# A change to a kernel

A Trainium2 kernel in raw Bass. Each change is traced through the code before it is run; then its result is given, and at the end why.

## The inputs

The reference program's inputs, by name, type and shape:

~~~text
x: float32 [32, 128, 128]
ctx_768: float32 [32, 128, 96]
mask_BxS_bk0: bool [32, 128]
L0_xattn_Wq: float32 [128, 128]
L0_xattn_Wkv: float32 [256, 96]
L0_ffn_router_w: float32 [128, 8]
L0_ffn_router_b: float32 [8]
L0_ffn_w1: float32 [8, 128, 256]
L0_ffn_b1: float32 [8, 256]
L0_ffn_w2: float32 [8, 256, 128]
L0_ffn_b2: float32 [8, 128]
L1_xattn_w_q: float32 [128, 1024]
L1_xattn_w_k: float32 [96, 1024]
L1_xattn_w_v: float32 [96, 1024]
L1_xattn_w_out: float32 [1024, 128]
L1_xattn_b_out: float32 [128]
L1_ffn_w_router: float32 [16, 128]
L1_ffn_gate_up_proj: float32 [16, 128, 512]
L1_ffn_down_proj: float32 [16, 256, 128]
L1_ffn_w_gate: float32 [256, 128]
L1_ffn_w_up: float32 [256, 128]
L1_ffn_w_down: float32 [128, 256]
~~~

## The kernel

This version passes the check below. Parts that the changes do not touch are left out, as marked.

~~~python
import numpy as np
import concourse.bass as bass
from concourse import mybir
from contextlib import ExitStack
F32 = mybir.dt.float32
BF16 = mybir.dt.bfloat16
I32 = mybir.dt.int32
U8 = mybir.dt.uint8
ALU = mybir.AluOpType
ACT = mybir.ActivationFunctionType
AX = mybir.AxisListType
NB = 32
P = 128
DM = 128
DC = 96
NH = 16
QH = 4
NQ = NH // QH
D0, D1 = 8, 64
NCH = NH * D1 // P
E0, F0, CAP = 8, 256, 1280
E1, F1 = 16, 256
EPS = 1e-5
LAST = NB - 1
def need(eng, sem, value):
    if isinstance(value, int) and value <= 0:
        return
    eng.wait_ge(sem, value)
def over_batches(eng, body):
    for b in range(-2, 3):
        body((b + 1) // 2, b - 2 * ((b + 1) // 2))
    with eng.Fori(1, NB // 2 - 2) as i:
        body(i, 1)
        body(i, 2)
    for b in range(NB - 3, NB + 2):
        body((b - 1) // 2, 2 - b % 2)
def inside(b):
    return not isinstance(b, int) or 0 <= b <= LAST
FILLS = (
    ((("q", 1), ("k", 1)), (("v", 1),), (), (("xT", 2),)),
    ((("q0", 1), ("k0", 1)), (("q1", 1), ("k1", 1)), (("v0", 1), ("oT0", -1)), (("v1", 1), ("oT1", -1), ("xT", 2))),
)
def number_fills(layer):
    numbers = {}
    for b in range(-2, NB + 2):
        for step in FILLS[layer]:
            for name, ahead in step:
                if 0 <= b + ahead <= LAST:
                    numbers[b, name] = len(numbers)
    return numbers
NUMBERS = (number_fills(0), number_fills(1))
def fill_of(layer, i, off, name):
    if isinstance(i, int):
        f = NUMBERS[layer][2 * i + off, name]
        return f % 2, f // 2
    per = sum(len(step) for step in FILLS[layer])
    f = NUMBERS[layer][2 + off, name]
    return f % 2, f // 2 + per * (i - 1)
def fill0(i, off, name):
    return fill_of(0, i, off, name)
def fill1(i, off, name):
    return fill_of(1, i, off, name)
NT0, PER = E0 * CAP // (2 * P), CAP // (2 * P)
NT1 = NB + E1
ZROW = E0 * CAP
RING = 8
ZR = 4
R0, R1 = 5, 4
LAG0, LAG1 = R0 + 3, R1 + 3
def over_pairs(eng, body):
    for i in range(2):
        body(i, 0)
        body(i, 1)
    with eng.Fori(2, NB // 2) as i:
        body(i, 0)
        body(i, 1)
    body(NB // 2, 0)
    body(NB // 2, 1)
def over_tiles0(eng, body, drain=2):
    for j in range(2 * PER):
        body(0, j)
    with eng.Fori(1, E0 // 2) as i:
        for j in range(2 * PER):
            body(i, j)
    for j in range(drain):
        body(E0 // 2, j)
def over_tiles1(eng, body, drain=2):
    for i in range(2):
        for u in range(R1):
            body(i, u)
    with eng.Fori(2, NT1 // R1) as i:
        for u in range(R1):
            body(i, u)
    for u in range(drain):
        body(NT1 // R1 + u // R1, u % R1)
def within(t, n):
    return not isinstance(t, int) or 0 <= t < n
def build(nc, a, out, stage=9):
    ctx = ExitStack()
    with ctx:
        def sb(name, shape, dt=F32):
            return ctx.enter_context(nc.sbuf_tensor(name, shape, dt))
        def sem(name):
            return ctx.enter_context(nc.semaphore(name))
# ... lines 105 to 118 left out
        wv0 = sb("wv0", [DC, DM])
        wq1 = sb("wq1", [DM, NH * D1])
        wk1 = sb("wk1", [DC, NH * D1])
        wv1 = sb("wv1", [DC, NH * D1])
        wo1 = sb("wo1", [P, NCH, DM])
        bo1 = sb("bo1", [P, DM])
        xn = [sb(f"xn{p}", [P, DM]) for p in range(2)]
        xnT = [sb(f"xnT{p}", [DM, P]) for p in range(2)]
        ctxT = [sb(f"ctxT{p}", [DC, P]) for p in range(2)]
        qpads = sb("qpads", [P, 2 * NH, P])
        qpad = [qpads[:, p * NH:(p + 1) * NH, :] for p in range(2)]
        kTs = sb("kTs", [P, 2 * NCH, P])
        kT = [kTs[:, p * NCH:(p + 1) * NCH, :] for p in range(2)]
        qT = [sb(f"qT{p}", [P, P]) for p in range(2)]
        qpadb = [sb(f"qpadb{p}", [P, NH, P], BF16) for p in range(2)]
        kTb = [sb(f"kTb{p}", [P, NCH, P], BF16) for p in range(2)]
        va0 = [[sb(f"va0{p}{n}", [P, NH, D0 + 1], BF16) for n in "hl"] for p in range(2)]
        va1 = [[sb(f"va1{p}{n}", [P, NH, D1 + 1], BF16) for n in "hl"] for p in range(2)]
        cm = [sb(f"cm{p}", [P, QH], BF16) for p in range(2)]
        cT = [sb(f"cT{p}", [QH, P], BF16) for p in range(2)]
        pT = [sb(f"pT{p}", [P, QH, P]) for p in range(2)]
        ph = [sb(f"ph{g}", [P, QH, P], BF16) for g in range(NQ)]
        pl = [sb(f"pl{g}", [P, QH, P], BF16) for g in range(NQ)]
        rden = sb("rden", [P, QH])
        o0 = sb("o0", [P, NH, D0])
        o1s = sb("o1s", [P, 2 * NH, D1])
        o1 = [o1s[:, p * NH:(p + 1) * NH, :] for p in range(2)]
        oT = sb("oT", [P, NCH, P])
        ysum = sb("ysum", [P, DM])
        xna = qpads
        tri = sb("tri", [P, P], BF16)
        ones = sb("ones", [P, P], BF16)
        rw = [sb("rw0", [DM, E0]), sb("rw1", [DM, E1])]
        rb0 = sb("rb0", [P, E0])
        rev = sb("rev", [P, E1])
        base0 = sb("base0", [P, E0])
        k128 = sb("k128", [P, NB])
        tiota = sb("tiota", [1, NT1])
        reset = sb("reset", [P, E1, NB])
        RT = [P, E1, NB]
        lg, pr, wk, oh1, oh2, rk = [sb(n, RT) for n in ("lg", "pr", "wk", "oh1", "oh2", "rk")]
        selb = sb("selb", RT, BF16)
        triw = wk[:, 0:P // NB, :].rearrange("p e b -> p (e b)")
        selw = rk[0:QH, :, :].rearrange("p e b -> p (e b)").rearrange("p (h n) -> p h n", h=QH)
        v1, v2, v3, v4 = [sb(n, [P, NB]) for n in ("v1", "v2", "v3", "v4")]
        wt = [sb(f"wt{k}", [P, NB]) for k in range(2)]
# ... lines 165 to 181 left out
        gu = sb("gu", [DM, E1, 2 * F1])
        dn = sb("dn", [P, E1, 2, DM])
        hid = [sb(f"hid{p}", [P, F1]) for p in range(2)]
        wgu = sb("wgu", [DM, 2 * F1])
        wdn = sb("wdn", [P, 2, DM])
        buf0 = nc.dram_tensor("buf0", (ZROW, DM), F32, kind="Internal").ap()
        eo0 = nc.dram_tensor("eo0", (ZROW + P, DM), F32, kind="Internal").ap()
        buf1 = nc.dram_tensor("buf1", (NT1 * P, DM), F32, kind="Internal").ap()
        eo1 = nc.dram_tensor("eo1", (NT1 * P, DM), F32, kind="Internal").ap()
        bank = [ctx.enter_context(nc.psum_tensor(f"bank{n}", [P, 512], F32)) for n in range(7)]
        cbank = ctx.enter_context(nc.psum_tensor("cbank", [P, 1024], BF16))
        s_bank, st_bank, pj_bank, o_bank = bank[0:2], bank[2:4], bank[4:6], bank[6]
        loaded = sem("loaded")
        masked = sem("masked")
        stat_done = sem("stat_done")
        ln_step = sem("ln_step")
        rstd_done = sem("rstd_done")
        const_done = sem("const_done")
        stored = sem("stored")
        zeroed = sem("zeroed")
        zset = sem("zset")
        rt = sem("rt")
        exp_in, exp_out = sem("exp_in"), sem("exp_out")
        sel_ready, rank_ready = sem("sel_ready"), sem("rank_ready")
        slots_ready = sem("slots_ready")
# ... lines 207 to 234 left out
        class Layer:
            def __init__(self, n):
# ... lines 237 to 243 left out
                self.qpad_done = sem(f"qpad_done{n}")
                self.cast_done = sem(f"cast_done{n}")
                self.kcast_done = sem(f"kcast_done{n}")
                self.vh_done = sem(f"vh_done{n}")
                self.ph_done = sem(f"ph_done{n}")
                self.pl_done = sem(f"pl_done{n}")
                self.c_full = sem(f"c_full{n}")
                self.c_free = sem(f"c_free{n}")
                self.st_full = sem(f"st_full{n}")
                self.exp_done = sem(f"exp_done{n}")
                self.pv_full = sem(f"pv_full{n}")
                self.rden_done = sem(f"rden_done{n}")
                self.pv_free = sem(f"pv_free{n}")
                self.y_full = sem(f"y_full{n}")
                self.y_free = sem(f"y_free{n}")
                self.x_done = sem(f"x_done{n}")
        L0, L1 = Layer(0), Layer(1)
        NZERO = -(-ZROW // (ZR * P)) + -(-NT1 // ZR) + 1
        with nc.Block() as block:
            NLOAD = 16 * 28
            @block.sync
            def _(sp):
                sp.dma_start(x[:, :, :], a["x"]).then_inc(loaded, 16)
                for dst, name in ((ident, "ident"), (selw, "sel"), (hmask, "hmask"), (mask8, "mask"),
                                  (mhalf, "mhalf"), (wq0, "wq0"), (wk0, "wk0"), (wv0, "wv0"),
# ... lines 269 to 272 left out
                    sp.dma_start(dst[(slice(None),) * len(dst.shape)], a[name]).then_inc(loaded, 16)
                def attention(L, fill, lastv):
                    def body(i, off):
                        b = 2 * i + off
                        if isinstance(b, int) and b < -1 or not inside(b + 1):
                            return
                        at = (b + 1) * P
                        if not isinstance(at, int):
                            at = sp.snap(at)
                        if inside(b - 1):
                            bk, k = fill(i, off - 2, lastv)
                            need(sp, L.pj_full[bk], k + 1)
                        sp.dma_start(ctxT[(off + 1) % 2][:, :], a["ctxT"][:, bass.ds(at, P)])\
                            .then_inc(L.ctx_in[(off + 1) % 2], 16)
                    over_batches(sp, body)
# ... lines 288 to 325 left out
                    def body(i, u):
                        t, us = R1 * i + u, (u - LAG1) % R1
                        if within(t, NT1):
                            need(sp, M1.xt_full, t - R1 + 1)
                            sp.dma_start(xs[u][:, 0, :], buf1[bass.ds(t * P, P), :]).then_inc(M1.xs_in[u], 16)
                        if within(t - LAG1, NT1):
                            sp.wait_ge(M1.y_evac, t - LAG1 + 1)
                            sp.dma_start(eo1[bass.ds((t - LAG1) * P, P), :], ysb[us][:, 0, :]).then_inc(M1.y_out[us], 16)
                    over_tiles1(sp, body, LAG1)
                if stage == 0:
                    sp.wait_ge(L0.x_done, NB)
                elif stage == 1:
                    sp.wait_ge(g_used, 2 * NB)
                elif stage == 2:
                    sp.wait_ge(L1.x_done, NB)
                else:
                    sp.wait_ge(g_used, 3 * NB)
# ... lines 343 to 345 left out
            def _(pool):
                for p in range(2):
                    for part in range(2):
                        nc.gpsimd.memset(va0[p][part][:, :, D0:D0 + 1], 1.0 - part).then_inc(const_done, 1)
                        nc.gpsimd.memset(va1[p][part][:, :, D1:D1 + 1], 1.0 - part).then_inc(const_done, 1)
                pool.wait_ge(loaded, NLOAD)
# ... lines 352 to 359 left out
                    def step(ins):
                        steps[0] += 1
                        ins.then_inc(ln_step, 1)
                        pool.wait_ge(ln_step, 9 * (n - 1) + steps[0])
# ... lines 364 to 377 left out
                def attention(L, fill, layer):
                    def body(i, off):
                        b = 2 * i + off
                        for g in range(NQ):
                            Q = NQ * b + g
                            if inside(b):
                                pool.wait_ge(L.exp_done, Q + 1)
                                pool.wait_ge(L.ph_done, Q + 1)
                                need(pool, L.pv_full, Q - 3)
                                nc.gpsimd.tensor_tensor(pl[g][:, :, :], pT[g % 2][:, :, :], ph[g][:, :, :],
                                                        ALU.subtract).then_inc(L.pl_done, 1)
                    over_batches(pool, body)
                attention(L0, fill0, 0)
                def keep_tokens(M):
                    def body(i, u):
                        b = 2 * i + u
                        if within(b, NB):
                            pool.wait_ge(M.xr_ready, b + 1)
                            nc.gpsimd.tensor_copy(xna[:, b, :], xn[u][:, :]).then_inc(M.xr_copied, 1)
                    over_pairs(pool, body)
                def scatter(M, ks, buf, bound):
                    for b in range(NB):
                        for k in ks:
                            nc.gpsimd.indirect_dma_start(
                                out=buf[:, :], out_offset=bass.IndirectOffsetOnAxis(ap=slot[k][:, b:b + 1], axis=0),
                                in_=xna[:, b, :], in_offset=None, bounds_check=bound, oob_is_err=False)\
                                .then_inc(M.scattered, 16)
                def gather(n0, ks, src):
                    n = n0
                    for b in range(NB):
                        for k in ks:
                            if n >= RING:
                                pool.wait_ge(g_used, n - RING + 1)
                            nc.gpsimd.indirect_dma_start(
                                out=gb[n % RING][:, :], out_offset=None, in_=src[:, :],
                                in_offset=bass.IndirectOffsetOnAxis(ap=slot[k][:, b:b + 1], axis=0))\
                                .then_inc(g_in[n % RING], 16)
                            n += 1
# ... lines 416 to 441 left out
            def _(pe):
                pe.wait_ge(loaded, NLOAD)
                pe.wait_ge(const_done, 12)
                def shifted(Q, g, j, last):
                    return nc.tensor.matmul(st_bank[g % 2][:, j * P:(j + 1) * P], sel[:, j, :], cT[g % 2][:, :],
                                            start=False, stop=last)
                def attention(L, fill, layer):
                    D = (D0, D1)[layer]
                    va = (va0, va1)[layer]
                    def evacuated(i, off, name):
                        bk, k = fill(i, off, name)
                        pe.wait_ge(L.pj_free[bk], k + 1)
                    def project(i, off, name, ahead):
                        b, p = 2 * i + off + ahead, (off + ahead) % 2
                        if not inside(b):
                            return
                        bk, k = fill(i, off, name)
                        need(pe, L.pj_free[bk], k)
                        ps = pj_bank[bk]
                        what, half = name[0], int(name[-1] == "1")
                        if name == "xT":
                            pe.wait_ge(L.xn_ready, b + 1)
                            last = nc.tensor.transpose(ps[:, 0:P], xn[p][:, :], ident[:, :])
                        elif what == "o":
                            pe.wait_ge(L.pv_free, NQ * b + 2 * half + 2)
                            for c in range(4):
                                last = nc.tensor.transpose(ps[:, c * P:(c + 1) * P],
                                                           o1[p][:, 8 * half + 2 * c:8 * half + 2 * c + 2, :], ident[:, :])
                        else:
                            if name in ("q", "q0"):
                                evacuated(i, off - 1, "xT")
                            if name in ("k", "k0"):
                                pe.wait_ge(L.ctx_in[p], 16 * (i + (off + 1) // 2 + 1))
                            if layer == 0 and what == "v":
                                last = nc.tensor.matmul(ps[:, 0:P], ctxT[p][:, :], wv0[:, :], start=True, stop=True)
                            elif what == "v":
                                last = nc.tensor.matmul(ps[:, :], ctxT[p][:, :], wv1[:, 512 * half:512 * (half + 1)],
                                                        start=True, stop=True)
                            else:
                                w = ((wq0, wk0), (wq1, wk1))[layer][what == "k"]
                                rhs = xnT[p] if what == "q" else ctxT[p]
                                for c in range(4 if layer else 1):
                                    n = 4 * half + c
                                    last = nc.tensor.matmul(ps[:, c * P:(c + 1) * P], w[:, n * P:(n + 1) * P],
                                                            rhs[:, :], start=True, stop=True)
                        last.then_inc(L.pj_full[bk], 1)
                    def body(i, off):
                        b = 2 * i + off
                        p, pn = off % 2, (off + 1) % 2
                        for g in range(NQ):
                            Q = NQ * b + g
# ... lines 493 to 495 left out
                            st = st_bank[g % 2]
                            if inside(b):
                                need(pe, L.exp_done, Q - 1)
                                if layer == 0:
                                    need(pe, L.ph_done, Q - 1)
                                    nc.tensor.matmul(st[:, :], kT[p][:, 0, :], qpad[p][:, QH * g:QH * (g + 1), :],
                                                     start=True, stop=False)
                                else:
# ... lines 504 to 519 left out
                            ps_ = p if g < 2 else pn
                            if inside(bs):
                                if layer == 0:
                                    pe.wait_ge(L.cast_done, NQ * bs + gs + 1)
                                    if gs == 0:
                                        pe.wait_ge(L.kcast_done, bs + 1)
                                elif gs % 2 == 0:
                                    pe.wait_ge(L.cast_done, 4 * bs + gs + 2)
                                need(pe, L.max_done, Q + 1)
                                for j in range(QH):
                                    h = QH * gs + j
                                    last = nc.tensor.matmul(s_bank[g % 2][:, j * P:(j + 1) * P], qpadb[ps_][:, h, :],
                                                            kTb[ps_][:, h // 2 if layer else 0, :], start=True, stop=True)
                                last.then_inc(L.s_full, 1)
                            for name, ahead in fills[1:]:
                                project(i, off, name, ahead)
                            if layer == 1 and g == 0 and inside(b - 2):
                                evacuated(i, off - 1, "oT1")
                                pe.wait_ge(L.pv_free, NQ * (b - 1) + (2 if inside(b - 1) else 0))
                                for c in range(NCH):
                                    last = nc.tensor.matmul(o_bank[:, 0:DM], oT[:, c, :], wo1[:, c, :],
                                                            start=(c == 0), stop=(c == NCH - 1))
                                last.then_inc(L.y_full, 1)
                            bo, go = b + (g - 2) // NQ, (g - 2) % NQ
                            po = p if g > 1 else pn
                            if inside(bo):
                                pe.wait_ge(L.pl_done, Q - 1)
                                if go == 0:
                                    evacuated(i, off - 1, "v" if layer == 0 else "v1")
                                need(pe, L.pv_free, Q - 2)
                                if layer == 1 and g == 0:
                                    need(pe, L.y_free, b - 1)
                                for j in range(QH):
                                    for n, (pp, part) in enumerate(((ph, 0), (ph, 1), (pl, 0), (pl, 1))):
                                        last = nc.tensor.matmul(o_bank[:, j * (D + 1):(j + 1) * (D + 1)],
                                                                pp[go][:, j, :], va[po][part][:, QH * go + j, :],
                                                                start=(n == 0), stop=(n == 3))
                                last.then_inc(L.pv_full, 1)
                    over_batches(pe, body)
                attention(L0, fill0, 0)
                def route(M, n):
                    E = (E0, E1)[n]
                    def transposed(b, u):
                        pe.wait_ge(M.xr_ready, b + 1)
                        need(pe, M.t_evac, b - 1)
                        nc.tensor.transpose(pj_bank[u][:, 0:P], xn[u][:, :], ident[:, :]).then_inc(M.t_full, 1)
                    def logits(b, u):
                        pe.wait_ge(M.t_evac, b + 1)
                        if n == 1:
                            need(pe, M.sh_done, b - 1)
                            for c in range(4):
                                nc.tensor.matmul(s_bank[u][:, c * P:(c + 1) * P], wgu[:, c * P:(c + 1) * P],
                                                 xnT[u][:, :], start=True, stop=True)
                        nc.tensor.matmul(o_bank[:, bass.ds(b * E, E)], xnT[u][:, :], rw[n][:, :],
                                         start=True, stop=True).then_inc(M.lg_done, 1)
                    def shared(b, u):
                        pe.wait_ge(M.sh_done, b + 1)
                        need(pe, M.sy_done, b - 1)
                        for c in range(2):
                            last = nc.tensor.matmul(st_bank[u][:, 0:DM], hT[u][:, c, 0:P], wdn[:, c, :],
                                                    start=(c == 0), stop=(c == 1))
                        last.then_inc(M.sy_full, 1)
                    def body(i, u):
                        b = 2 * i + u
                        if within(b, NB):
                            transposed(b, u)
                        if within(b - 1, NB):
                            logits(b - 1, 1 - u)
                        if n == 1 and within(b - 2, NB):
                            shared(b - 2, u)
                    over_pairs(pe, body)
                def ranks(n):
                    cols = (E0, E1)[n] * NB
                    flat = selb[:, 0:(E0, E1)[n], :].rearrange("p e b -> p (e b)")
                    pe.wait_ge(sel_ready, n + 1)
                    nc.tensor.matmul(s_bank[0][:, 0:cols], tri[:, :], flat, start=True, stop=True)
                    nc.tensor.matmul(s_bank[1][:, 0:cols], ones[:, :], flat, start=True, stop=True)\
                        .then_inc(rank_ready, 1)
# ... lines 598 to 634 left out
                if stage >= 3:
# ... lines 636 to 640 left out
                    def expert_of(u):
                        return pe.snap((now[u] if u >= 0 else before[u + R1]), min_val=0, max_val=E1 - 1)
                    def body(i, u):
# ... lines 644 to 650 left out
                        if within(t, NT1):
                            pe.wait_ge(M1.xs_in[u], 16 * (i + 1))
                            need(pe, M1.xt_evac, t - 1)
                            nc.tensor.transpose(pj_bank[q][:, 0:P], xs[u][:, 0, :], ident[:, :]).then_inc(M1.xt_full, 1)
                        if within(t - 1, NT1):
                            e = expert_of(u - 1)
# ... lines 657 to 660 left out
                        if within(t - 2, NT1):
                            pe.wait_ge(M1.h_done, t - 1)
                            need(pe, M1.ht_evac, t - 3)
                            for f in range(2):
                                last = nc.tensor.transpose(st_bank[q][:, f * P:(f + 1) * P], hid[q][:, f * P:(f + 1) * P],
                                                           ident[:, :])
                            last.then_inc(M1.ht_full, 1)
                        if within(t - 3, NT1):
# ... lines 669 to 671 left out
                            for f in range(2):
                                last = nc.tensor.matmul(o_bank[:, 0:DM], hT[1 - q][:, f, 0:P],
                                                        dn[:, bass.ds(e, 1), f, :].squeeze(1),
                                                        start=(f == 0), stop=(f == 1))
# ... lines 676 to 678 left out
            def _(act):
                def attention(L, fill, layer):
                    D = (D0, D1)[layer]
                    def take(i, off, name, ahead):
                        b, p = 2 * i + off + ahead, (off + ahead) % 2
                        if not inside(b):
                            return
                        bk, k = fill(i, off, name)
                        act.wait_ge(L.pj_full[bk], k + 1)
                        ps, what, half = pj_bank[bk], name[0], int(name[-1] == "1")
                        if name == "xT":
                            if inside(b - 2):
                                bq, kq = fill(i, off - 1, ("q", "q1")[layer])
                                need(act, L.pj_full[bq], kq + 1)
                            nc.scalar.copy(xnT[p][:, :], ps[:, 0:P]).then_inc(L.pj_free[bk], 1)
                        elif name == "q":
                            need(act, L.qpad_done, NQ * (b - 1))
                            nc.scalar.copy(qT[p][:, :], ps[:, 0:P]).then_inc(L.pj_free[bk], 1)
                        elif what == "q":
                            need(act, L.st_full, NQ * (b - 1))
                            for r in range(2):
                                rows = slice(D1 * r, D1 * (r + 1))
                                dst = qpad[p][rows, :, :].rearrange("p (c r) n -> p c r n", r=2)
                                last = nc.scalar.copy(dst[:, 4 * half:4 * half + 4, r, :],
                                                      ps[rows, :].rearrange("p (c n) -> p c n", c=4))
                            last.then_inc(L.pj_free[bk], 1)
                        elif what == "k":
                            need(act, L.st_full, NQ * (b - 1))
                            n = 4 if layer else 1
                            nc.scalar.copy(kT[p][:, 4 * half:4 * half + n, :], ps[:, 0:n * P])\
                                .then_inc(L.pj_free[bk], 1)
                        elif what == "v":
                            need(act, L.pv_full, NQ * (b - 1))
                            n = NH // 2 if layer else NH
                            nc.scalar.copy((va0, va1)[layer][p][0][:, n * half:n * half + n, 0:D],
                                           ps[:, 0:n * D].rearrange("p (h d) -> p h d", d=D)).then_inc(L.vh_done, 1)
                        else:
                            need(act, L.y_full, b)
                            nc.scalar.copy(oT[:, 4 * half:4 * half + 4, :], ps[:, :]).then_inc(L.pj_free[bk], 1)
                    def body(i, off):
                        b = 2 * i + off
                        pn = (off + 1) % 2
                        for g in range(NQ):
                            Q = NQ * b + g
# ... lines 723 to 725 left out
                            if inside(b + (g + 1) // NQ):
                                act.wait_ge(L.c_full, Q + 2)
                                need(act, L.st_full, Q)
                                nc.scalar.copy(cT[(g + 1) % 2][:, :], cbank[0:QH, 0:P]).then_inc(L.c_free, 1)
                            if inside(b):
                                act.wait_ge(L.st_full, Q + 1)
# ... lines 732 to 738 left out
                            if layer == 0:
                                bq, gq = (b, 3) if g == 0 else (b + 1, g - 1)
                                pq = off % 2 if g == 0 else pn
                                if inside(bq):
                                    act.wait_ge(L.qpad_done, NQ * bq + gq + 1)
                                    need(act, L.s_full, NQ * (bq - 2) + gq + 1)
                                    hs = slice(QH * gq, QH * gq + QH)
# ... lines 746 to 751 left out
                    def body(i, u):
                        b = 2 * i + u
                        if within(b, NB):
                            act.wait_ge(M.t_full, b + 1)
                            need(act, M.lg_done, b - 1)
                            nc.scalar.copy(xnT[u][:, :], pj_bank[u][:, 0:P]).then_inc(M.t_evac, 1)
                        if n == 1 and within(b - 1, NB):
                            act.wait_ge(M.lg_done, b)
                            need(act, M.sh_done, b - 2)
                            nc.scalar.activation(sg[1 - u][:, :, :], s_bank[1 - u][:, 0:2 * P], ACT.Silu)\
                                .then_inc(M.sg_done, 1)
# ... lines 763 to 806 left out
            def _(dve):
                dve.wait_ge(loaded, NLOAD)
                def stat(b):
                    nc.vector.bn_stats(stats[:, b, :], x[:, b, :]).then_inc(stat_done, 1)
                with dve.Fori(0, NB) as b:
                    stat(b)
                dve.wait_ge(rstd_done, 1)
                dve.wait_ge(masked, 1)
                nc.vector.tensor_tensor(rstd[:, :], rstd[:, :], mask[:, :], ALU.mult).then_inc(masked, 1)
                dve.wait_ge(masked, 2)
                def attention(L, fill, layer):
                    D = (D0, D1)[layer]
                    def normed(b, p):
                        nc.vector.tensor_scalar(xn[p][:, :], x[:, b, :], mean[:, bass.ds(b, 1)], rstd[:, bass.ds(b, 1)],
                                                ALU.subtract, ALU.mult).then_inc(L.xn_ready, 1)
                    def evacuated(i, off, name):
                        bk, k = fill(i, off, name)
                        dve.wait_ge(L.pj_free[bk], k + 1)
                    def low_values(i, off, name, ahead):
                        b, p = 2 * i + off + ahead, (off + ahead) % 2
                        if not inside(b):
                            return
                        bk, k = fill(i, off, name)
                        n = 2 if layer else 1
                        half, nh = int(name == "v1"), NH // n
                        va = (va0, va1)[layer][p]
                        dve.wait_ge(L.vh_done, n * b + half + 1)
                        need(dve, L.pv_full, NQ * (b - 1))
                        nc.vector.tensor_tensor(va[1][:, nh * half:nh * half + nh, 0:D],
                                                pj_bank[bk][:, 0:nh * D].rearrange("p (h d) -> p h d", d=D),
                                                va[0][:, nh * half:nh * half + nh, 0:D], ALU.subtract)\
                            .then_inc(L.pj_free[bk], 1)
                    def body(i, off):
                        b = 2 * i + off
                        p, pn = off % 2, (off + 1) % 2
                        for g in range(NQ):
                            Q = NQ * b + g
                            if layer == 0:
                                bq, gq = (b, 3) if g == 0 else (b + 1, g - 1)
                                pq = p if g == 0 else pn
                                if inside(bq):
                                    if gq == 0:
                                        evacuated(i, off, "q")
                                        evacuated(i, off, "k")
                                        need(dve, L.s_full, NQ * b)
                                        nc.vector.tensor_copy(kTb[pn][:, 0, :], kT[pn][:, 0, :])\
                                            .then_inc(L.kcast_done, 1)
                                    need(dve, L.st_full, NQ * (bq - 2) + gq + 1)
                                    hs = slice(QH * gq, QH * gq + QH)
                                    nc.vector.tensor_tensor(qpad[pq][:, hs, :],
                                                            qT[pq][:, :].unsqueeze(1).broadcast_to([P, QH, P]),
                                                            hmask[:, hs].unsqueeze(2).broadcast_to([P, QH, P]),
                                                            ALU.mult).then_inc(L.qpad_done, 1)
                            elif g < 2 and inside(b + 1):
                                need(dve, L.s_full, NQ * b)
                                hs, cs = slice(8 * g, 8 * g + 8), slice(4 * g, 4 * g + 4)
                                evacuated(i, off, f"q{g}")
                                nc.vector.tensor_copy(qpadb[pn][:, hs, :], qpad[pn][:, hs, :]).then_inc(L.cast_done, 1)
                                evacuated(i, off, f"k{g}")
                                nc.vector.tensor_copy(kTb[pn][:, cs, :], kT[pn][:, cs, :]).then_inc(L.cast_done, 1)
                            if g == 2 and inside(b + 2):
                                if inside(b):
                                    bx, kx = fill(i, off - 2, "xT")
                                    need(dve, L.pj_full[bx], kx + 1)
                                normed(b + 2, p)
                            for name, ahead in FILLS[layer][g]:
                                if name[0] == "v":
                                    low_values(i, off, name, ahead)
                            if layer == 1 and inside(b):
                                dve.wait_ge(L.exp_done, Q + 1)
                                need(dve, L.pv_full, Q - 3)
                                nc.vector.tensor_copy(ph[g][:, :, :], pT[g % 2][:, :, :]).then_inc(L.ph_done, 1)
                            if inside(b + (g + 2) // NQ):
                                dve.wait_ge(L.s_full, Q + 3)
                                need(dve, L.c_full, Q + 1)
                                nc.vector.reduce_max(cm[g % 2][:, :], s_bank[g % 2][:, :].rearrange("p (h k) -> p h k", h=QH),
                                                     AX.X).then_inc(L.max_done, 1)
                            if layer == 1 and g == 0 and inside(b - 2):
                                dve.wait_ge(L.y_full, b - 1)
                                nc.vector.tensor_tensor(ysum[:, :], o_bank[:, 0:DM], bo1[:, :], ALU.add)\
                                    .then_inc(L.y_free, 1)
                                dve.wait_ge(L.y_free, b - 1)
                                nc.vector.tensor_tensor(x[:, b - 2, :], x[:, b - 2, :], ysum[:, :], ALU.add)\
                                    .then_inc(L.x_done, 1)
                                dve.wait_ge(L.x_done, b - 1)
                                stat(b - 2)
                            bo, go = b + (g - 2) // NQ, (g - 2) % NQ
                            po = p if g > 1 else pn
                            if inside(bo):
                                dve.wait_ge(L.pv_full, Q - 1)
                                ov = o_bank[:, 0:QH * (D + 1)].rearrange("p (h d) -> p h d", d=D + 1)
                                nc.vector.reciprocal(rden[:, :], ov[:, :, D]).then_inc(L.rden_done, 1)
                                dve.wait_ge(L.rden_done, Q - 1)
                                o = o0 if layer == 0 else o1[po]
                                nc.vector.tensor_tensor(o[:, QH * go:QH * (go + 1), :], ov[:, :, 0:D],
                                                        rden[:, :].unsqueeze(2).broadcast_to([P, QH, D]), ALU.mult)\
                                    .then_inc(L.pv_free, 1)
                            if layer == 0 and inside(bo) and go == NQ - 1:
                                dve.wait_ge(L.pv_free, Q - 1)
                                nc.vector.tensor_tensor(x[:, bo, :], x[:, bo, :],
                                                        o0[:, :, :].rearrange("p h d -> p (h d)"), ALU.add)\
                                    .then_inc(L.x_done, 1)
                                dve.wait_ge(L.x_done, bo + 1)
                                stat(bo)
                    over_batches(dve, body)
                attention(L0, fill0, 0)
                chain = [0]
                def link(ins):
                    chain[0] += 1
                    ins.then_inc(rt, 1)
                    dve.wait_ge(rt, chain[0])
                def route(M, n, base):
                    dve.wait_ge(rstd_done, base)
                    def body(i, u):
                        b = 2 * i + u
                        if within(b, NB):
                            need(dve, M.t_full, b - 1)
                            need(dve, M.xr_copied, b - 1)
                            nc.vector.tensor_scalar(xn[u][:, :], x[:, b, :], mean[:, bass.ds(b, 1)],
                                                    rstd[:, bass.ds(b, 1)], ALU.subtract, ALU.mult)\
                                .then_inc(M.xr_ready, 1)
                            if n == 1:
                                nc.vector.tensor_scalar(xna[:, b, :], x[:, b, :], mean[:, bass.ds(b, 1)],
                                                        rstd[:, bass.ds(b, 1)], ALU.subtract, ALU.mult)\
                                    .then_inc(M.xr_copied, 1)
                        if n == 1 and within(b - 1, NB):
                            dve.wait_ge(M.sg_done, b)
                            need(dve, M.sy_full, b - 2)
                            nc.vector.tensor_tensor(hT[1 - u][:, :, 0:P], sg[1 - u][:, :, :],
                                                    s_bank[1 - u][:, 2 * P:4 * P].rearrange("p (c n) -> p c n", c=2),
                                                    ALU.mult).then_inc(M.sh_done, 1)
                        if n == 1 and within(b - 2, NB):
                            dve.wait_ge(M.sy_full, b - 1)
                            nc.vector.tensor_tensor(x[:, b - 2, :], x[:, b - 2, :], st_bank[u][:, 0:DM], ALU.add)\
                                .then_inc(M.sy_done, 1)
                    over_pairs(dve, body)
                def top(E, src, oh, best):
                    tt = nc.vector.tensor_tensor
                    by_token = "p e b -> p b e"
                    link(nc.vector.reduce_max(best[:, :], src[:, 0:E, :].rearrange(by_token), AX.X))
                    link(tt(wk[:, 0:E, :], src[:, 0:E, :], best[:, :].unsqueeze(1).broadcast_to([P, E, NB]), ALU.is_equal))
                    link(tt(wk[:, 0:E, :], wk[:, 0:E, :], rev[:, 0:E].unsqueeze(2).broadcast_to([P, E, NB]), ALU.mult))
                    link(nc.vector.reduce_max(v3[:, :], wk[:, 0:E, :].rearrange(by_token), AX.X))
                    link(tt(oh[:, 0:E, :], rev[:, 0:E].unsqueeze(2).broadcast_to([P, E, NB]),
                            v3[:, :].unsqueeze(1).broadcast_to([P, E, NB]), ALU.is_equal))
                def rank(n, E):
                    tt = nc.vector.tensor_tensor
                    dve.wait_ge(rank_ready, n + 1)
                    fl = "p e b -> p (e b)"
                    cols = E * NB
                    link(nc.vector.tensor_tensor_scan(wk[:, 0:E, :].rearrange(fl), reset[:, 0:E, :].rearrange(fl),
                                                      s_bank[1][:, 0:cols], 0.0, ALU.mult, ALU.add))
                    link(tt(rk[:, 0:E, :].rearrange(fl), wk[:, 0:E, :].rearrange(fl), s_bank[1][:, 0:cols], ALU.subtract))
                    link(tt(rk[:, 0:E, :].rearrange(fl), rk[:, 0:E, :].rearrange(fl), s_bank[0][:, 0:cols], ALU.add))
                def to_slot(E, oh, k, add):
                    link(nc.vector.tensor_tensor(wk[:, 0:E, :], oh[:, 0:E, :], rk[:, 0:E, :], ALU.mult))
                    link(nc.vector.reduce_sum(v4[:, :], wk[:, 0:E, :].rearrange("p e b -> p b e"), AX.X))
                    nc.vector.tensor_scalar(slot[k][:, :], v4[:, :], float(add), None, ALU.add).then_inc(slots_ready, 1)
                def add_gathered(n0, ks, weights, stats_too):
                    n = n0
                    for b in range(NB):
                        for k in ks:
                            dve.wait_ge(g_in[n % RING], 16 * (n // RING + 1))
                            g = gb[n % RING]
                            if weights:
                                nc.vector.scalar_tensor_tensor(x[:, b, :], g[:, :], wt[k][:, b:b + 1], x[:, b, :],
                                                               ALU.mult, ALU.add).then_inc(g_used, 1)
                            else:
                                nc.vector.tensor_tensor(x[:, b, :], x[:, b, :], g[:, :], ALU.add).then_inc(g_used, 1)
                            n += 1
                            dve.wait_ge(g_used, n)
# ... lines 978 to 980 left out
                if stage >= 1:
                    route(M0, 0, 2)
                    dve.wait_ge(M0.lg_done, NB)
                    E = E0
# ... lines 985 to 996 left out
                    top(E, pr, oh2, v2)
                    tt(selb[:, r, :], oh1[:, r, :], oh2[:, r, :], ALU.add).then_inc(sel_ready, 1)
                    link(tt(v3[:, :], v1[:, :], v2[:, :], ALU.add))
                    link(ts(v4[:, :], v3[:, :], 1e-9, None, ALU.max))
# ... lines 1001 to 1009 left out
                    def body(i, j):
                        q, t = j % 2, 2 * PER * i + j
                        if within(t - 2, NT0):
                            u = (j - 2) % (2 * PER) // PER
                            dve.wait_ge(M0.y_full, t - 1)
                            r = (j - 2) % R0
                            if within(t - 2 - R0, NT0):
                                dve.wait_ge(M0.y_out[r], 16 * (2 * PER // R0 * i + (j - 2) // R0))
                            nc.vector.tensor_tensor(ysb[r][:, :, :], st_bank[q][:, 0:2 * DM].rearrange("p (h d) -> p h d", h=2),
                                                    b2s[u][:, :].unsqueeze(1).broadcast_to([P, 2, DM]), ALU.add)\
                                .then_inc(M0.y_evac, 1)
# ... lines 1021 to 1025 left out
                if stage >= 3:
                    route(M1, 1, 4)
                    E = E1
# ... lines 1029 to 1053 left out
                    def body(i, u):
                        t, q = R1 * i + u, u % 2
                        if within(t - 1, NT1):
                            dve.wait_ge(M1.h_act, t)
                            need(dve, M1.ht_full, t - 3 + 1)
                            nc.vector.tensor_tensor(hid[1 - q][:, :], sg[1 - q][:, :, :].rearrange("p c n -> p (c n)"),
                                                    s_bank[1 - q][:, 2 * P:4 * P], ALU.mult).then_inc(M1.h_done, 1)
                        if within(t - 3, NT1):
                            dve.wait_ge(M1.y_full, t - 2)
                            r = (u - 3) % R1
                            if within(t - 3 - R1, NT1):
                                dve.wait_ge(M1.y_out[r], 16 * (i + (u - 3) // R1))
                            nc.vector.tensor_copy(ysb[r][:, 0, :], o_bank[:, 0:DM]).then_inc(M1.y_evac, 1)
                    over_tiles1(dve, body, 3)
                    add_gathered(2 * NB, (2,), False, False)
def kernel(x, ctx_768, mask_BxS_bk0, L0_xattn_Wq, L0_xattn_Wkv, L0_ffn_router_w, L0_ffn_router_b, L0_ffn_w1,
# ... lines 1070 to 1074 left out
    def lay(v):
        return np.ascontiguousarray(v)
# ... lines 1077 to 1119 left out
    a = {n: nc.dram_tensor(f"in_{n}", v.shape, mybir.dt.from_np(v.dtype), kind="ExternalInput").ap()
         for n, v in arrays.items()}
    out = nc.dram_tensor("out", (P, NB, DM), F32, kind="ExternalOutput").ap()
# ... lines 1123 to 1126 left out
~~~

## The check

Each version is built for the chip and then run in the instruction-level simulator with its race detector on. The run must end, and the outputs must be finite and agree with the reference within bounds. A version can fail by a data race, a semaphore race, a deadlock, NaN or inf, wrong values, a read of memory that it has not written, or a refusal by the build. The simulator fills memory that was never written with NaN and refuses most reads of bytes that still belong to an earlier tile.

## Change 1, to the kernel above

~~~diff
--- before.py
+++ after.py
@@ -37,7 +37,7 @@
 def inside(b):
     return not isinstance(b, int) or 0 <= b <= LAST
 FILLS = (
-    ((("q", 1), ("k", 1)), (("v", 1),), (), (("xT", 2),)),
+    ((("k", 1),), (("v", 1),), (("xT", 2),), (("q", 2),)),
     ((("q0", 1), ("k0", 1)), (("q1", 1), ("k1", 1)), (("v0", 1), ("oT0", -1)), (("v1", 1), ("oT1", -1), ("xT", 2))),
 )
 def number_fills(layer):
@@ -191,6 +191,8 @@
         bank = [ctx.enter_context(nc.psum_tensor(f"bank{n}", [P, 512], F32)) for n in range(7)]
         cbank = ctx.enter_context(nc.psum_tensor("cbank", [P, 1024], BF16))
         s_bank, st_bank, pj_bank, o_bank = bank[0:2], bank[2:4], bank[4:6], bank[6]
+        def o_half(g):
+            return 2 * P * (g % 2)
         loaded = sem("loaded")
         masked = sem("masked")
         stat_done = sem("stat_done")
@@ -469,7 +471,7 @@
                                                            o1[p][:, 8 * half + 2 * c:8 * half + 2 * c + 2, :], ident[:, :])
                         else:
                             if name in ("q", "q0"):
-                                evacuated(i, off - 1, "xT")
+                                evacuated(i, off + layer * -1, "xT")
                             if name in ("k", "k0"):
                                 pe.wait_ge(L.ctx_in[p], 16 * (i + (off + 1) // 2 + 1))
                             if layer == 0 and what == "v":
@@ -546,12 +548,13 @@
                                 pe.wait_ge(L.pl_done, Q - 1)
                                 if go == 0:
                                     evacuated(i, off - 1, "v" if layer == 0 else "v1")
-                                need(pe, L.pv_free, Q - 2)
+                                need(pe, L.pv_free, Q - 3 + layer)
+                                at = 0 if layer else o_half(g)
                                 if layer == 1 and g == 0:
                                     need(pe, L.y_free, b - 1)
                                 for j in range(QH):
                                     for n, (pp, part) in enumerate(((ph, 0), (ph, 1), (pl, 0), (pl, 1))):
-                                        last = nc.tensor.matmul(o_bank[:, j * (D + 1):(j + 1) * (D + 1)],
+                                        last = nc.tensor.matmul(o_bank[:, at + j * (D + 1):at + (j + 1) * (D + 1)],
                                                                 pp[go][:, j, :], va[po][part][:, QH * go + j, :],
                                                                 start=(n == 0), stop=(n == 3))
                                 last.then_inc(L.pv_full, 1)
@@ -688,7 +691,7 @@
                         ps, what, half = pj_bank[bk], name[0], int(name[-1] == "1")
                         if name == "xT":
                             if inside(b - 2):
-                                bq, kq = fill(i, off - 1, ("q", "q1")[layer])
+                                bq, kq = fill(i, off - 2, "q") if layer == 0 else fill(i, off - 1, "q1")
                                 need(act, L.pj_full[bq], kq + 1)
                             nc.scalar.copy(xnT[p][:, :], ps[:, 0:P]).then_inc(L.pj_free[bk], 1)
                         elif name == "q":
@@ -819,6 +822,8 @@
                     def normed(b, p):
                         nc.vector.tensor_scalar(xn[p][:, :], x[:, b, :], mean[:, bass.ds(b, 1)], rstd[:, bass.ds(b, 1)],
                                                 ALU.subtract, ALU.mult).then_inc(L.xn_ready, 1)
+                    def heads(at, D):
+                        return o_bank[:, at:at + QH * (D + 1)].rearrange("p (h d) -> p h d", d=D + 1)
                     def evacuated(i, off, name):
                         bk, k = fill(i, off, name)
                         dve.wait_ge(L.pj_free[bk], k + 1)
@@ -846,7 +851,7 @@
                                 pq = p if g == 0 else pn
                                 if inside(bq):
                                     if gq == 0:
-                                        evacuated(i, off, "q")
+                                        evacuated(i, off - 1, "q")
                                         evacuated(i, off, "k")
                                         need(dve, L.s_full, NQ * b)
                                         nc.vector.tensor_copy(kTb[pn][:, 0, :], kT[pn][:, 0, :])\
@@ -864,7 +869,18 @@
                                 nc.vector.tensor_copy(qpadb[pn][:, hs, :], qpad[pn][:, hs, :]).then_inc(L.cast_done, 1)
                                 evacuated(i, off, f"k{g}")
                                 nc.vector.tensor_copy(kTb[pn][:, cs, :], kT[pn][:, cs, :]).then_inc(L.cast_done, 1)
-                            if g == 2 and inside(b + 2):
+                            bd, gd = b + (g - 3) // NQ, (g - 3) % NQ
+                            if layer == 0 and inside(bd):
+                                dve.wait_ge(L.rden_done, Q - 2)
+                                if gd == 0:
+                                    need(dve, L.x_done, bd)
+                                nc.vector.tensor_tensor(o0[:, QH * gd:QH * (gd + 1), :], heads(o_half(gd), D)[:, :, 0:D],
+                                                        rden[:, :].unsqueeze(2).broadcast_to([P, QH, D]), ALU.mult)\
+                                    .then_inc(L.pv_free, 1)
+                            if layer == 0 and g == 3 and inside(b - 1):
+                                dve.wait_ge(L.x_done, b)
+                                stat(b - 1)
+                            if g == 1 + layer and inside(b + 2):
                                 if inside(b):
                                     bx, kx = fill(i, off - 2, "xT")
                                     need(dve, L.pj_full[bx], kx + 1)
@@ -892,22 +908,22 @@
                                 stat(b - 2)
                             bo, go = b + (g - 2) // NQ, (g - 2) % NQ
                             po = p if g > 1 else pn
-                            if inside(bo):
+                            if layer == 0 and inside(bo):
                                 dve.wait_ge(L.pv_full, Q - 1)
-                                ov = o_bank[:, 0:QH * (D + 1)].rearrange("p (h d) -> p h d", d=D + 1)
+                                nc.vector.reciprocal(rden[:, :], heads(o_half(g), D)[:, :, D]).then_inc(L.rden_done, 1)
+                            if layer == 0 and g == 2 and inside(b - 1):
+                                dve.wait_ge(L.pv_free, NQ * b)
+                                nc.vector.tensor_tensor(x[:, b - 1, :], x[:, b - 1, :],
+                                                        o0[:, :, :].rearrange("p h d -> p (h d)"), ALU.add)\
+                                    .then_inc(L.x_done, 1)
+                            if layer == 1 and inside(bo):
+                                dve.wait_ge(L.pv_full, Q - 1)
+                                ov = heads(0, D)
                                 nc.vector.reciprocal(rden[:, :], ov[:, :, D]).then_inc(L.rden_done, 1)
                                 dve.wait_ge(L.rden_done, Q - 1)
-                                o = o0 if layer == 0 else o1[po]
-                                nc.vector.tensor_tensor(o[:, QH * go:QH * (go + 1), :], ov[:, :, 0:D],
+                                nc.vector.tensor_tensor(o1[po][:, QH * go:QH * (go + 1), :], ov[:, :, 0:D],
                                                         rden[:, :].unsqueeze(2).broadcast_to([P, QH, D]), ALU.mult)\
                                     .then_inc(L.pv_free, 1)
-                            if layer == 0 and inside(bo) and go == NQ - 1:
-                                dve.wait_ge(L.pv_free, Q - 1)
-                                nc.vector.tensor_tensor(x[:, bo, :], x[:, bo, :],
-                                                        o0[:, :, :].rearrange("p h d -> p (h d)"), ALU.add)\
-                                    .then_inc(L.x_done, 1)
-                                dve.wait_ge(L.x_done, bo + 1)
-                                stat(bo)
                     over_batches(dve, body)
                 attention(L0, fill0, 0)
                 chain = [0]
~~~

### Trace

**Step 1. The diff, hunk by hunk.**
- `FILLS[0]` becomes k(+1), v(+1), xT(+2), q(+2), one per step. This touches `pj_bank`, `pj_full`, `pj_free`.
- `o_half(g)` gives column 0 or 256 of `o_bank`.
- PE q projection: layer 0 waits for the xT of the same iteration.
- PE PV matmuls: layer 0 waits `pv_free` Q-3 instead of Q-2, and writes at `at`.
- ACT xT copy: layer 0 waits for `fill(i, off - 2, "q")`.
- DVE: `heads` is added. The q wait becomes `off - 1`. The multiply from `o_bank` to `o0` moves one step later, the x add goes to g=2, `stat` to g=3, and `normed` to g=1. Layer 1 keeps its combined form.

**Step 2. Are the fill numbers consistent, loop included?**
b=-2 gives xT 0, q 1. b=-1 gives k 2, v 3, xT 4, q 5. b=0 gives 6, 7, 8, 9. So k and xT use bank 0, and v and q use bank 1. `per` is 4, and two batches make eight fills, so each bank advances 4 per trip. For i=1, off=1, b=3 gives k 18, count 9. At i=2 it is 9+4=13, which matches b=5 (k=26, 13). At the tail, b=29 has xT and q for batch 31, and b=30 has k 126 and v 127. Every key that is looked up exists.

**Step 3. Can mixed increments of `pj_free[1]` race?**
DVE increments after v and ACT after q. The PE issues fill k only after `need(pe, L.pj_free[bk], k)`, so the two increments alternate strictly. That line closes it.

**Step 4. q and xT lifetimes.**
At iteration b, g=2 transposes x(b+2) and g=3 projects q(b+2) after `evacuated(i, off + layer * -1, "xT")`, with `off + 0` for layer 0. The parity `(off+2)%2` agrees. ACT overwrites `xnT[p]` only after q(b), which is fill b-2, exactly `off - 2`. For b=0 that key is (-2,"q") and exists. ACT writes `qT[p]` for b+2 after `qpad_done >= 4(b+1)`, so all four groups of batch b have read it. DVE at iteration b, g=1 reads q(b+1), filled in iteration b-1, and `evacuated(i, off - 1, "q")` names it. For b=-1 the key is (-2,"q"). For b=30 it is (29,"q"). Both exist.

**Step 5. `normed` at g=1.**
It rewrites `xn[p]` for b+2. The earlier reader is the transpose of batch b, fill (b-2,"xT"), and the `pj_full[bx]` wait still covers it. The PE transpose at g=2 waits `xn_ready`. `ctxT` is reused after v, which the PE issues after k, so that wait still covers both.

**Step 6. Is there a cycle of waits?**
DVE step Q multiplies group Q-3 after `rden_done >= Q-2`, raised by the reciprocal of its own step Q-1. PE step Q needs `pv_free >= Q-3`, raised by the multiply of group Q-4 in DVE step Q-1. DVE step Q then waits `pv_full >= Q-1`, raised by PE step Q. `normed` (DVE g=1), the transpose (PE g=2), the copy (ACT g=2) and q (PE g=3) follow each other. No printed cycle appears.

**Step 7. `o0` and x.**
At g=2 of b, the multiply has bd=b-1, gd=3 and raises `pv_free` to 4b. The add of batch b-1 waits for `NQ * b`. `x_done` becomes b, and g=3 waits for b before `stat(b-1)` and before the multiply with gd=0 rewrites `o0`. In the last trips, b=32, g=2 adds batch 31, and g=3 takes its statistics. At b=33, `inside(b - 1)` is false. The values and the total of 32 `x_done` hold.

**Step 8. What orders PE against DVE in `o_bank`?**
Take b=1, g=0, so Q=4. PE step 4 writes group 2 at column `o_half(0)` = 0, up to column 36, after `pv_free >= 1`. That count covers only group 0. Group 1 lies at column 256. Its readers are the DVE reciprocal in step 3 and the DVE multiply in step 4. Both columns are in `o_bank`, one 512-column fp32 tensor, hence one 2 KiB bank. Both accesses cover all 128 partitions.

The half written is not the half read, so no bytes overlap. Group 0 shared the written half, and `pv_free >= 1` closes that. A `start=True` matmul clears only the written bits, not the data, and group 1 is complete, so no value is lost by accumulation.

**Step 9. Does another chain order the multiply?**
PE step Q waits `cast_done` for group Q+3. Behind it lies ACT's `qpad_done` wait, and `qpad` of group Q+3 is made at the head of DVE step Q. The reciprocal of group Q-3, in DVE step Q-1, is queued earlier than that `qpad`, so it is ordered. The multiply of group Q-3 comes after the `qpad` in DVE step Q. `max_done >= Q+1` comes from DVE step Q-2. `pl_done >= Q-1` comes from Pool, whose printed waits are on `exp_done`, `ph_done` and `pv_full`. None needs `pv_free` at Q-2. In the old form `need(pe, L.pv_free, Q - 2)` ordered exactly this read. The relaxed wait leaves the DVE read of group Q-3 and the PE write of group Q-2 unordered.

The page "PSUM — Partial Sum Buffer" in the Trainium skill says a TensorE write and a VectorE read in the same bank and 32-partition quadrant collide even at disjoint columns. The hardware does not arbitrate; it raises an error and can return wrong data. Splitting a bank into halves is therefore no separation. The pair recurs at every middle Q, in the loop too.

**Step 10. `rden`.**
In DVE step Q the multiply reads `rden`, and the reciprocal of group Q-2 overwrites it later in the step. The wait between, `pv_full >= Q-1`, reflects `pv_free >= Q-3` only, so no semaphore says the multiply ended. This is a write after a read; wrong data is not shown. It is a second suspicion. The read after write is closed by `rden_done`.

**Step 11. Operand legality and omitted lines.**
`heads` yields fp32 PSUM views, one PSUM input per DVE instruction, with columns below 292. That is legal. Layer 1 keeps `pv_free` Q-2 and column 0. The omitted PE head (lines 493 to 495) and ACT lines 723 to 725, 732 to 738 and 746 to 751 are not printed. No printed line suggests that they wait for `pv_free` in layer 0.

**Step 12. Weighing.**
Fill numbering, lifetimes and counts hold, and values would be right if the accesses never met. The fault is the unordered same-bank pair on `o_bank`, first possible at Q=4, permitted by `need(pe, L.pv_free, Q - 3 + layer)`. The `rden` reuse ranks below it. The forecast is a data race, reported as a PSUM bank conflict. The remaining doubt is whether the detector compares banks or only bytes.

Verdict before the run: it fails with a data race (chance of passing: 27 in 100).

### Result

The version failed with a data race.

~~~text
PsumBankConflict: PSUM bank conflict (core 0): PE WRITE(bank6) and the earlier DVE READ(bank6) both use PSUM bank 6, partitions 0-31, and nothing orders them: the earlier instruction is DVE instruction #54 and engine PE is only synchronized with DVE instructions through #51.
Prior Instruction I-7104 : DVE TensorTensor wait:S[rden_done0]>=1 out=[dt.float32@o0_set:[[128, 128], [1, 32]]] in=[dt.float32@bank6_set:[[512, 128], [9, 4], [1, 8]], dt.float32@rden_set:[[4, 128], [1, 4], [0, 8]]] op=AluOpType.mult  update:S[pv_free0]++1
Current Instruction I-1913 :  PE Matmult wait:S[pl_done0]>=2 out=[dt.float32@bank6_set+256:[[512, 128], [1, 9]]] in=[dt.bfloat16@va00h_set+36:[[144, 128], [1, 9]], dt.bfloat16@ph1_set:[[512, 128], [1, 128]]] start_tensor_calc=True stop_tensor_calc=False tile_size=(128, 128) tile_position=(0, 0) 
~~~

## Trying a fix

Step 9 names this fault. At Q=3, PE writes group 1 (`ph1`, `bank6_set+256`) while DVE instruction #54 reads group 0 for `pv_free0`; PE is synchronized only through #51. The PV wait must again count that multiply: Q-2. Two halves remain one bank.

~~~diff
--- before.py
+++ after.py
@@ -549,5 +549,5 @@
                                 if go == 0:
                                     evacuated(i, off - 1, "v" if layer == 0 else "v1")
-                                need(pe, L.pv_free, Q - 3 + layer)
+                                need(pe, L.pv_free, Q - 2)
                                 at = 0 if layer else o_half(g)
                                 if layer == 1 and g == 0:
~~~

PE step Q now waits for the multiply of group Q-3, which stands in DVE step Q before its `pv_full` wait. Its own `rden_done` rests on PE step Q-1, so no printed cycle arises. The same wait also orders the `rden` reuse of step 10. The new fills and split multiply stay. The main risk is a second fault in the omitted ACT or PE lines, hidden by this early stop. Chance of passing: 88 in 100.

The patched version passed the check.

The pass confirms that `pv_free` at `Q - 2` closes the reported pair, and it bears out the forecast; the patched version was not run on a chip. The patch cures the fault. It gives up the overlap of one group's PV matmuls with the previous group's multiply, so the halves of `o_half` no longer buy one. The new fills and the later multiply stay. The named risk in left-out lines was a guess, and no such fault showed.

## Why change 1 failed

The deciding rule is in the Trainium skill's page "PSUM — Partial Sum Buffer": two engines that touch one bank and quadrant must be ordered, disjoint columns included. Before the change, the guard `need(pe, L.pv_free, Q - 2)` supplied that order, and the multiply stood in the same DVE step as its reciprocal. On a chip, accesses that overlapped in time would give error status 1004 and mostly wrong data for the reader; no chip run is shown.

The trace in hindsight. The verdict before the run was right, and by the real cause: step 8 set out the same-bank pair, and step 9 searched for another order.

Step 12, "first possible at Q=4", is false: Q=3 already has the pair, because the guard's value is 0 there and `need` returns without a wait.

Step 9, "`cast_done` for group Q+3", is false: the count is Q+3 but the group is Q+2. Its `qpad` heads DVE step Q-1, ahead of the reciprocal of group Q-3 in that step. So "so it is ordered" does not follow from that chain. It is false at the reported Q=3. Counted through the printed DVE code, #51 is the `reduce_max` of DVE step 2, #52 the reciprocal of group 0 and #54 its multiply, so PE was not synchronized with the reciprocal either. The wait at `Q - 2` covers both, because the multiply that raises `pv_free` itself waits for `rden_done` of that reciprocal.

The result settles that the detector compares banks. It also fits step 11's guess that the left-out lines do not wait for `pv_free` in layer 0.

Step 10's second suspicion goes with the same guard. In the patched version `pv_full >= Q-1` comes from a PE step that waited for `pv_free` at Q-2, so the multiply has read `rden` before the next reciprocal writes it.

To carry over. When a change relaxes a PSUM reuse wait because the data now alternates between column halves, check whether both halves lie in one bank and quadrant. If they do, accesses of two engines to them still need an order, from this wait or from another chain. Also evaluate the relaxed wait at the first trips, where its value can fall to 0 and vanish.
